# A change to a kernel

A Trainium2 kernel in raw Bass. Each change is traced through the code before it is run; then its result is given, and at the end why.

## The inputs

The reference program's inputs, by name, type and shape:

~~~text
L0_attn_x: float32 [16, 256, 128]
L0_attn_Wq: float32 [128, 128]
L0_attn_bq: float32 [128]
L0_attn_Wk: float32 [128, 128]
L0_attn_bk: float32 [128]
L0_attn_Wv: float32 [128, 128]
L0_attn_bv: float32 [128]
L0_attn_Wo: float32 [128, 128]
L0_attn_bo: float32 [128]
L0_ffn_wqkv: float32 [2, 128, 1536]
L0_ffn_q_scale: float32 [2, 64]
L0_ffn_k_scale: float32 [2, 64]
L0_ffn_wo: float32 [2, 512, 128]
L0_ffn_ln_g: float32 [2, 128]
L0_ffn_ln_b: float32 [2, 128]
L0_ffn_w1: float32 [2, 128, 682]
L0_ffn_b1: float32 [2, 682]
L0_ffn_w2: float32 [2, 341, 128]
L0_ffn_b2: float32 [2, 128]
~~~

## The kernel

This version passes the check below. Parts that the changes do not touch are left out, as marked.

~~~python
from contextlib import ExitStack
import numpy as np
import concourse.bass as bass
from concourse import mybir
F32 = mybir.dt.float32
F32R = mybir.dt.float32r
BF16 = mybir.dt.bfloat16
ALU = mybir.AluOpType
ACT = mybir.ActivationFunctionType
AX = mybir.AxisListType.X
AXY = mybir.AxisListType.XY
P = 128
SEQS, T, C = 16, 256, 128
TILES = T // P
STREAMS = 4
ROUNDS = SEQS // STREAMS
LAYERS = 2
LOCAL_HEADS, LOCAL_D = 8, 64
WINDOW = 64
INNER = LOCAL_HEADS * LOCAL_D
HID = int(C * 4 * 2 / 3)
FULL_HEADS, FULL_D = 16, 8
PAD_D = 32
CHUNKS = INNER // P
HALF = C // 2
HID_ROWS = [min(P, HID - P * n) for n in range((HID + P - 1) // P)]
HC = len(HID_ROWS)
EPS = 1e-5
NORM_FLOOR = 1e-12
MASKED = -1e30
STACKED = (0, 1, 2)
LOW_BLOCK = (1, 2)
FULL_SCALE = float(np.float32(1.0) / np.sqrt(np.float32(FULL_D)))
UNIT = 4
BLOCKS_MAX = 12
SCORE_BANKS = 3
POOL_BANKS = 5
UNITS_KEPT = 2
ROPES = 3
SQUARES = 2
PHASES = [("D", "enter"), ("A", 0), ("D", "mid"), ("A", 1), ("D", "to_full"), ("A", "full"),
          ("D", "from_full"), ("A", 0), ("D", "mid"), ("A", 1), ("D", "leave")]
LEAVE = 10
EARLY = 1
DENSE_LAYER = {"mid": 0, "to_full": 1, "leave": 1}
QKV_LAYER = {"enter": 0, "mid": 1, "from_full": 0}
def is_full(phase):
    return PHASES[phase][1] == "full"
def heads_of(phase):
    return FULL_HEADS if is_full(phase) else LOCAL_HEADS
def units_of(phase):
    return heads_of(phase) // UNIT
# ... lines 53 to 80 left out
PE, ACTE, DVE, POOL = range(4)
# ... lines 82 to 102 left out
URGENT = {"LNH": -0.35, "NORM": -0.15, "LNT": 14.99, "W1": 4.0, "W2": -16.05, "XADD": -2.72, "WO": 16.68, "WOF":
          53.25, "SPLIT": 4.18, "STATE": 38.05, "LNX": 8.51, "X": 0.04, "N": -0.24, "T": -2.46, "V": 14.39, "VAL":
          4.99, "VALF": 2.43, "R": -5.16, "QF": 18.66}
def passes(step):
    kind, _, ph, n = step
    if kind == "S":
        return [(PE, (0.62 if n % 3 else 0.77) if is_full(ph) else 1.06)]
# ... lines 110 to 118 stand in the diff
    if engine == ACTE:
        return {"X": "Exp", "W1": "Gelu"}.get(kind)
    if engine != PE:
        return None
    if kind == "S":
        return "32x128" if is_full(ph) else "64x64"
    if kind == "V":
        return "128x32" if is_full(ph) else "128x64"
    return "128x128"
def unit_of(step):
    kind, s, ph, n = step
    if kind in ("X", "T"):
        n //= banks_of_unit(ph)
    elif kind == "S":
        n = n // 3 if is_full(ph) else n
    return ("N", s, ph, n)
def banks_scored(step):
    _, s, ph, n = step
    return [("X", s, ph, n)] if is_full(ph) else [("X", s, ph, 2 * n), ("X", s, ph, 2 * n + 1)]
# ... lines 138 to 143 stand in the diff
    first = {}
    at = 0
    for turn in turns:
        first[turn] = at
        at += heads_of(turn[1])
    age, lines = {}, {"S": [], "X": [], "N": [], "T": [], "V": []}
    for s, ph in turns:
        n_units, per = units_of(ph), banks_of_unit(ph)
        counts = {"S": n_units * (per if is_full(ph) else 1), "X": n_units * per, "N": n_units, "T": n_units * per, "V": n_units}
        for kind, n in counts.items():
# ... lines 154 to 157 left out
    for s, ph in dense:
# ... lines 159 to 166 left out
    after = {}
    def wait(step, part, other, other_part=-1, more=0.0):
        after.setdefault((step, part), []).append((other, other_part % len(passes(other)), more))
    w2_before = None
    for start, front, back in parts:
# ... lines 172 to 178 left out
        for n, x in enumerate(front):
            age[x] = start + FRONT_AT + FRONT_SHIFT[x[2]] + SPACING * n
            if n and x[0] != "W1":
                wait(x, 0, front[n - 1])
            elif n:
                wait(x, 0, [y for y in front if y[0] == "LNT"][0])
        for n, x in enumerate(back):
            age[x] = start + BACK_AT + BACK_SHIFT[x[2]] + SPACING * n
            wait(x, 0, front[-1])
            if x[0] == "R":
                wait(x, 0, ("Q",) + x[1:])
        s, ph = front[0][1:3]
        if ph == 0 and s >= STREAMS:
            wait(front[0], 0, ("XADD", s - STREAMS, LEAVE, 0), more=STORING)
        elif ph:
            for u in range(units_of(ph - 1)):
                wait(front[0], 0, ("V", s, ph - 1, u))
        if ("S", s, ph + 1, 0) in age:
            for x in back:
                wait(("S", s, ph + 1, 0), 0, x)
                if x[0] == "VAL":
                    wait(("V", s, ph + 1, 0), 0, x, more=SHIFT)
        gates = [x for x in front if x[0] == "W1"]
        if gates:
            if w2_before is not None:
                wait(gates[0], 0, w2_before, 0)
            w2_before = [x for x in front if x[0] == "W2"][0]
            wait(gates[0], 1, gates[-1], 0)
            for x, y in zip(gates[1:], gates):
                wait(x, 1, y, 1)
    banks = lines["X"]
    for x in lines["S"]:
        for y in banks_scored(x):
            wait(y, 0, x)
            if banks.index(y) >= SCORE_BANKS:
                wait(x, 0, banks[banks.index(y) - SCORE_BANKS])
    units = lines["N"]
    earlier_unit = {x: units[g - UNITS_KEPT] for g, x in enumerate(units) if g >= UNITS_KEPT}
    for x in banks:
        wait(unit_of(x), 0, x)
        if unit_of(x) in earlier_unit:
            before = earlier_unit[unit_of(x)]
# ... lines 221 to 232 stand in the diff
        wait(x, 2, ropes[u])
    for x, before in zip(ropes[SQUARES:], ropes):
        wait(x, 1, before, 2)
    for x, before in zip(lines.get("QF", [])[1:], lines.get("QF", [])):
        wait(x, 1, before, 2)
    waiting = [[] for _ in range(4)]
    for line in lines.values():
        for n, x in enumerate(line):
            for part, (engine, _) in enumerate(passes(x)):
                if part:
                    wait(x, part, x, part - 1)
                elif n:
                    wait(x, 0, line[n - 1], 0)
                waiting[engine].append((age[x] - (URGENT.get(x[0], 0.0) if engine != PE else 0.0), x, part))
# ... lines 247 to 249 left out
def lay_out(waiting, after):
# ... lines 251 to 253 left out
    while any(waiting):
        best = None
        for engine in range(4):
            choice = None
            for entry in waiting[engine][:60]:
                _, x, part = entry
# ... lines 260 to 285 left out
        start, engine, entry, bank = best
        _, x, part = entry
# ... lines 288 to 327 left out
ORDER, PE_ORDER, ACT_ORDER, DVE_ORDER, POOL_ORDER, BANK_OF, DONE_AT = lay_out(*plan(
# ... lines 329 to 331 left out
    BANK_OF[_step] = (_n % (POOL_BANKS - 1), None)
_FILLS = [x for x in PE_FIRST if x[0] in POOLED]
for _n, _step in enumerate(_FILLS[POOL_BANKS - 1:]):
    BANK_OF[_step] = (BANK_OF[_step][0], _FILLS[_n])
def served():
    at = {x: DONE_AT[x, 1] for x in ORDER if x[0] == "VAL"}
    at.update({x: DONE_AT[x, 1] for x in ORDER if x[0] == "XADD" and x[2] == LEAVE})
    at.update({x: DONE_AT[x, 0] for x in ORDER if x[0] == "COPY" and x[1] + STREAMS < SEQS})
    return sorted(at, key=lambda x: at[x])
# ... lines 341 to 350 left out
SCORE_NO = {y: n for n, y in enumerate(y for x in PE_ORDER if x[0] == "S" for y in banks_scored(x))}
SCORED_AT = {n: x for x, n in SCORE_NO.items()}
UNIT_NO = {x: n for n, x in enumerate(x for x in DVE_ORDER if x[0] == "N")}
UNIT_AT = {n: x for x, n in UNIT_NO.items()}
def ropes_before(back):
    out = {}
    for order in (PE_FIRST, PE_ORDER):
        ropes = [x for x in order if x[0] == "Q"]
        out.update(zip(ropes[back:], ropes))
    return out
ROPE_BEFORE = ropes_before(ROPES)
SQUARES_BEFORE = ropes_before(SQUARES)
def high_before():
# ... lines 364 to 369 stand in the diff
def unit_before(step):
    return UNIT_AT.get(UNIT_NO[unit_of(step)] - UNITS_KEPT)
def emits(step):
    kind = step[0]
# ... lines 374 to 382 stand in the diff
        "LNX": {"vector_step": 1, "var_ready": 1, "pool_step": 1, "rstd_ready": 1},
        "NORM": {"normed": 1},
        "LNT": {"high_ready": 1, "split_ready": 1},
        "W1": {"gelu_ready": 1, "hidden_ready": 1},
        "W2": {"state_ready": 1},
        "WOF": {"state_ready": 1},
# ... lines 389 to 394 left out
        "R": {"qk_ready": 1},
        "QF": {"high_parts": 1, "stacked": 1},
    }[kind].copy()
    if kind in DENSE:
        out["bank_filled"] = 1
    return out
RELEASES = {"WO": "state_ready", "NORM": "normed", "LNT": "split_ready", "W1": "hidden_ready",
# ... lines 402 to 414 stand in the diff
    for order, names in zip(orders, COUNTED):
        for step in order:
            for name, n in emits(step).items():
                if name in names and n:
                    total[name] += n
# ... lines 420 to 423 left out
def macaron(nc: bass.Bass, a, out):
    with ExitStack() as ctx:
        def sb(name, shape, dt=F32):
            return ctx.enter_context(nc.sbuf_tensor(name, shape, dt))
        def psum(name):
            return ctx.enter_context(nc.psum_tensor(name, [P, 512], F32))
        def sem(name):
            return ctx.enter_context(nc.semaphore(name))
# ... lines 432 to 436 left out
        wf_lo = sb("wf_lo", [P, 3, FULL_HEADS * PAD_D], F32R)
        wo = sb("wo", [P, LAYERS, CHUNKS, C])
        w2 = sb("w2", [P, LAYERS, HC, C])
        wof = sb("wof", [P, CHUNKS, C])
        lng = sb("lng", [P, LAYERS])
        lnb = sb("lnb", [P, LAYERS])
        b1 = sb("b1", [P, LAYERS, 2 * HC])
# ... lines 444 to 449 stand in the diff
        rope = sb("rope", [P, LAYERS, TILES, 2, 2, LOCAL_D])
# ... lines 451 to 457 stand in the diff
        prob_inv = sb("prob_inv", [P, UNITS_KEPT, 8])
        def per_stream(name, shape, dt=F32, streams=range(STREAMS)):
            return [sb(f"{name}{s}", shape, dt) for s in streams]
        x_in = per_stream("x_in", [P, TILES, C])
        x_sb = per_stream("x_sb", [P, TILES, C])
        state = per_stream("state", [P, T + 1])
        normal = per_stream("normal", [P, TILES, C])
        y_t = [x[:].rearrange("p t c -> p (t c)") for x in normal]
        bn = per_stream("bn", [P, TILES, 6])
        mean_var = per_stream("mean_var", [P, TILES, 2])
        var_eps = per_stream("var_eps", [P, TILES])
# ... lines 469 to 472 left out
        sums = sb("sums", [P, ROPES, LOCAL_HEADS])
# ... lines 474 to 486 left out
        with ExitStack() as setup:
            def staged(name, shape):
                return setup.enter_context(nc.sbuf_tensor(name, shape, F32))
# ... lines 490 to 499 left out
        o_full = [x[:].rearrange("p t (c q) -> p (t c) q", q=T) for x in between]
# ... lines 501 to 506 left out
        probs = sb("probs", [P, UNITS_KEPT, BLOCKS_MAX, P])
        turned = sb("turned", [P, UNITS_KEPT, BLOCKS_MAX * P])
        ps_scores = [psum(f"ps_scores{n}") for n in range(SCORE_BANKS)]
        ps_pool = [psum(f"ps_pool{n}") for n in range(POOL_BANKS)]
        ps_fold = ps_pool[POOL_BANKS - 1]
        entry_loaded = sem("entry_loaded")
        w_loaded = sem("w_loaded")
        f_loaded = sem("f_loaded")
# ... lines 515 to 523 left out
        sems = {name: sem(name) for name in TOTAL}
        def count(name, step, back=0):
            if step in NTH_FIRST.get(name, {}):
                return NTH_FIRST[name][step] - back
            return START[name] + NTH[name][step] - back
        def later(name, steps):
            return max(count(name, x) for x in steps)
        block = ctx.enter_context(nc.Block())
        x_dram = a["L0_attn_x"].rearrange("s (t p) c -> s p t c", p=P)
# ... lines 533 to 541 stand in the diff
        @block.sync
        def _(sp):
            def load_x(s):
                sp.dma_start(x_in[s][:], x_dram[s]).then_inc(x_loaded[s], 16)
            for s in range(EARLY):
# ... lines 547 to 551 left out
            with nc.allow_non_contiguous_dma(reason="bias columns, once"):
# ... lines 553 to 566 left out
                for l in range(LAYERS):
# ... lines 568 to 571 left out
                    for m in range(2 * HC):
                        at, rows = w1_cols(m)
# ... lines 574 to 580 left out
                for j in range(P // PAD_D):
                    rows = slice(PAD_D * j, PAD_D * j + FULL_D)
                    for b, name in enumerate(("L0_attn_bq", "L0_attn_bk", "L0_attn_bv")):
                        for part in STACKED if b < 2 else (0,):
                            at = PAD_D * j + FULL_D * part
                            order = "(j c d) -> j d c" if b < 2 else "(c j d) -> j d c"
                            sp.dma_start(biasf[at:at + FULL_D, b, :], a[name].rearrange(order, j=4, d=FULL_D)[j]).then_inc(f_loaded, 16)
                            m += 1
                    sp.dma_start(wof[rows], a["L0_attn_Wo"].rearrange("(c j d) n -> j d c n", j=4, d=FULL_D)[j]).then_inc(f_loaded, 16)
                    m += 1
                assert m == N_FLOADS
            def store(s):
                sp.wait_ge(sems["x_ready"], count("x_ready", ("XADD", s, LEAVE, 0)))
                sp.dma_start(out_dram[s], x_sb[s][:]).then_inc(stored[s], 16)
            def shift(step):
                s, t = step[1], step[3]
                sp.wait_ge(sems["values_ready"], count("values_ready", step))
# ... lines 598 to 600 left out
            def load_next(step):
                sp.wait_ge(sems["x_taken"], count("x_taken", step))
# ... lines 603 to 620 left out
        def _(pool):
            nc.gpsimd.memset(neg_half[:], -0.5)
            nc.gpsimd.memset(ident[:], 0.0).then_inc(cleared, 1)
            pool.wait_ge(cleared, 1)
            n = 1
            def select(t, base, step, chan, op, fill):
                nonlocal n
                nc.gpsimd.affine_select(out=t, in_=t, compare_op=op, fill=fill, base=base,
                                        pattern=[[0, n_] for n_ in t.shape[1:-1]] + [[step, t.shape[-1]]],
                                        channel_multiplier=chan).then_inc(cleared, 1)
                n += 1
                pool.wait_ge(cleared, n)
# ... lines 633 to 637 left out
            nc.gpsimd.memset(wof[:], 0.0).then_inc(pads_cleared, 1)
            def norm_scale(step):
                s = step[1]
                pool.wait_ge(sems["var_ready"], count("var_ready", step))
                nc.gpsimd.tensor_scalar(var_eps[s][:], mean_var[s][:, :, 1], EPS, None, ALU.add).then_inc(sems["pool_step"], 1)
                pool.wait_ge(sems["pool_step"], count("pool_step", step))
                nc.gpsimd.tensor_tensor(rstd[s][:], var_eps[s][:], neg_half[:, 0:TILES], ALU.pow).then_inc(sems["rstd_ready"], 1)
            def rope_join(step):
                u = ROPE_NO[step] % ROPES
                pool.wait_ge(sems["rope_parts"], count("rope_parts", step))
# ... lines 648 to 654 left out
                pool.wait_ge(sems["squares_summed"], count("squares_summed", step))
                nc.gpsimd.tensor_scalar(sums_floor[:, u], sums[:, u], NORM_FLOOR * NORM_FLOOR, None,
                                        ALU.max).then_inc(sems["pool_step"], 1)
                pool.wait_ge(sems["pool_step"], count("pool_step", step, 1))
                nc.gpsimd.tensor_tensor(rnorm[:, u], sums_floor[:, u], neg_half[:], ALU.pow).then_inc(sems["pool_step"], 1)
                if step in ROPE_BEFORE:
                    before = ROPE_BEFORE[step]
                    pool.wait_ge(sems["bank_filled"], count("bank_filled", ("R",) + before[1:]))
                pool.wait_ge(sems["pool_step"], count("pool_step", step))
                nc.gpsimd.tensor_tensor(roped[:, u].rearrange("p (h d) -> p h d", d=LOCAL_D),
                                        joined,
                                        rnorm[:, u].rearrange("p (h o) -> p h o", o=1).to_broadcast([P, LOCAL_HEADS, LOCAL_D]),
                                        ALU.mult).then_inc(sems["rope_ready"], 1)
# ... lines 668 to 675 left out
            nc.gpsimd.memset(ident_b[:], 0.0)
            nc.gpsimd.memset(mask_local[:], 0.0)
            nc.gpsimd.memset(mask_full[:], 0.0).then_inc(cleared, 1)
            n += 1
            pool.wait_ge(cleared, n)
            select(ident_b[:], 0, -1, 1, ALU.not_equal, 1.0)
            for rows in (slice(0, HALF), slice(HALF, P)):
# ... lines 683 to 691 stand in the diff
            assert n == N_CLEARED, n
            for step in POOL_FIRST:
                if step[0] == "Q":
                    take(step)
            for step in POOL_ORDER:
                take(step)
        @block.scalar
        def _(act):
            def exp_scores(step):
                _, s, ph, k = step
                u, bank = UNIT_NO[unit_of(step)] % UNITS_KEPT, ps_scores[SCORE_NO[step] % SCORE_BANKS]
                act.wait_ge(sems["max_ready"], count("max_ready", step))
# ... lines 704 to 709 stand in the diff
                    blocks = [(h, h, 1) for h in range(UNIT)]
                else:
                    blocks = [(UNIT + 2 * h, UNIT + h, 2) for h in (2 * (k % 3) - 2, 2 * (k % 3) - 1)]
                at = 0
                for block, row, wide in blocks:
                    last = nc.scalar.activation(probs[:, u, block:block + wide].rearrange("p b j -> p (b j)"),
                                                bank[:, at:at + P * wide], ACT.Exp, bias=neg_max[:, u, row:row + 1],
                                                accum_out=prob_sum[:, u, row:row + 1])
                    at += P * wide
                last.then_inc(sems["probs_ready"], 1)
            def copy_turned(step):
                _, s, ph, k = step
                u, bank = UNIT_NO[unit_of(step)] % UNITS_KEPT, ps_pool[BANK_OF[step][0]]
                act.wait_ge(sems["probs_turned"], count("probs_turned", step))
                before = unit_before(step)
                if before is not None:
                    act.wait_ge(sems["heads_summed"], count("heads_summed", sums_of(before)))
                if is_full(ph):
                    dst = turned[:, u].rearrange("p (h x) -> p h x", h=UNIT)[:, :, P * (k % 3):P * (k % 3 + 1)]
                    src = bank[:].rearrange("p (h x) -> p h x", h=UNIT)
                else:
                    dst, src = turned[:, u, 4 * P * (k % 2):4 * P * (k % 2 + 1)], bank[:]
                nc.scalar.activation(dst, src, ACT.Copy).then_inc(sems["turned_copied"], 1)
            def copy_heads(step):
                s, ph, m = step[1:]
# ... lines 735 to 742 stand in the diff
            def dense(step):
                kind, s, ph, n = step
                bank = ps_pool[BANK_OF[step][0]]
                act.wait_ge(sems["bank_filled"], count("bank_filled", step))
                if kind == "STATE":
                    nc.scalar.activation(state[s][0:HALF, 0:T], bank[0:HALF, 0:T], ACT.Copy)
                    nc.scalar.activation(state[s][HALF:C, 1:T + 1], bank[HALF:C, 0:T], ACT.Copy).then_inc(sems["state_set"], 1)
                if kind == "LNT":
                    nc.scalar.activation(h_hi[s][:], bank[:, 0:T], ACT.Copy).then_inc(sems["high_ready"], 1)
                if kind == "Q":
                    u = ROPE_NO[step]
                    if step in SQUARES_BEFORE:
                        act.wait_ge(sems["squares_summed"], count("squares_summed", SQUARES_BEFORE[step]))
                    nc.scalar.activation(squares[:, u % SQUARES], bank[:], ACT.Square).then_inc(sems["squares_ready"], 1)
                if kind in ("VAL", "VALF"):
                    nc.scalar.activation(val[s][:, n], bank[:], ACT.Copy).then_inc(sems["values_ready"], 1)
                if kind == "R":
                    dst = (q_t if n % 2 == 0 else k_t)[s]
                    nc.scalar.activation(dst[:, :, P * (n // 2):P * (n // 2 + 1)],
                                         bank[:].rearrange("p (c q) -> p c q", c=CHUNKS), ACT.Copy).then_inc(sems["qk_ready"], 1)
                if kind == "QF":
                    if step in STACKED_BEFORE:
                        act.wait_ge(sems["stacked"], count("stacked", STACKED_BEFORE[step]))
                    w = n // 2
                    for m in range(2):
                        c = 2 * (n % 2) + m
                        last = nc.scalar.activation(high[:, m], bank[:, T * m:T * (m + 1)], ACT.Identity,
                                                    bias=low_bias[:, w, c:c + 1], scale=low_rows[:, w:w + 1])
                    last.then_inc(sems["high_parts"], 1)
                if kind == "W1":
                    l, rows = DENSE_LAYER[PHASES[ph][1]], HID_ROWS[n]
                    nc.scalar.activation(gelu[0:rows, n], bank[0:rows, 0:T], ACT.Gelu,
                                         bias=b1f[0:rows, l, HC + n:HC + n + 1]).then_inc(sems["gelu_ready"], 1)
# ... lines 776 to 788 left out
        def _(dve):
# ... lines 790 to 809 left out
            def prepare(part):
# ... lines 811 to 817 left out
                if part == 1:
                    nc.vector.tensor_copy(w1_hi[:], scaled1[:])
                    for m in range(3):
                        for block in STACKED if m < 2 else (0,):
                            for j in range(UNIT):
                                to = padded[:, m, j::UNIT] if m < 2 else padded[:, m, UNIT * j:UNIT * (j + 1)]
                                of = stagef[:, m, UNIT * FULL_D * j:UNIT * FULL_D * (j + 1)]
# ... lines 825 to 836 left out
                                                 wf_hi[:].bitcast(F32), ALU.subtract))
            def prepare_biases():
                dve.wait_ge(fold_summed, 1)
                for l in range(LAYERS):
                    for m in range(2 * HC):
# ... lines 842 to 847 stand in the diff
                    ones = ident[:].rearrange("p (j r) -> p j r", r=PAD_D)[:, :, FULL_D * block:FULL_D * (block + 1)]
                    last = nc.vector.tensor_reduce(low_rows[:, m:m + 1], ones, AXY, ALU.add, negate=True)
                link(last)
                for m in range(2):
                    last = nc.vector.tensor_scalar(low_bias[:, m], biasf[:, m], low_rows[:, m:m + 1], None, ALU.mult)
                last.then_inc(weights_ready, 1)
                dve.wait_ge(weights_ready, 1)
                dve.wait_ge(cleared, N_CLEARED)
            def row_max(step):
                _, s, ph, k = step
                u, bank = UNIT_NO[unit_of(step)] % UNITS_KEPT, ps_scores[SCORE_NO[step] % SCORE_BANKS]
                dve.wait_ge(sems["scores_ready"], count("scores_ready", scores_of(step)))
# ... lines 860 to 864 left out
                else:
                    at = UNIT + 2 * (k % 3 - 1)
                    dst, src = neg_max[:, u, at:at + 2], bank[:].rearrange("p (h j) -> p h j", h=2)
                nc.vector.tensor_reduce(dst, src, AX, ALU.max, negate=True).then_inc(sems["max_ready"], 1)
            def scale_probs(step):
                _, s, ph, n = step
# ... lines 871 to 884 stand in the diff
                    last = nc.vector.bn_stats(bn[s][:, t], source[t])
                last.then_inc(sems["vector_step"], 1)
                dve.wait_ge(sems["vector_step"], count("vector_step", step))
                for t in range(TILES):
                    last = nc.vector.bn_aggr(mean_var[s][:, t], bn[s][:, t])
                last.then_inc(sems["var_ready"], 1)
            def normalise(step, source):
                s = step[1]
                dve.wait_ge(sems["rstd_ready"], count("rstd_ready", last_step({"LNH", "LNX"}, step)))
# ... lines 894 to 896 left out
                last.then_inc(sems["normed"], 1)
            def add_to_state(s, bank, dst, bias):
# ... lines 899 to 906 left out
                last.then_inc(sems["state_ready"], 1)
            def dense(step):
# ... lines 909 to 911 left out
                if kind == "COPY":
# ... lines 913 to 915 left out
                    nc.vector.tensor_copy(x_sb[s][:], x_in[s][:]).then_inc(sems["x_taken"], 1)
                elif kind == "LNX":
                    before = last_step({"XADD", "COPY"}, step)
                    name = "x_taken" if before[0] == "COPY" else "x_ready"
                    dve.wait_ge(sems[name], count(name, before))
                    layer_norm(step, [x_sb[s][:, t] for t in range(TILES)])
                elif kind == "NORM":
                    before = last_step({"LNH", "LNX"}, step)
# ... lines 924 to 928 left out
                elif kind == "SPLIT":
                    if last_step({"STATE", "W2"}, step)[0] == "STATE":
                        dve.wait_ge(sems["state_set"], count("state_set", last_step({"STATE"}, step)))
                    else:
                        dve.wait_ge(sems["state_ready"], count("state_ready", last_step({"W2"}, step)))
                    nc.vector.tensor_copy(h_hi[s][:], state[s][:, 0:T]).then_inc(sems["vector_step"], 1)
                    dve.wait_ge(sems["vector_step"], count("vector_step", step))
                    nc.vector.tensor_tensor(h_lo[s][:], state[s][:, 0:T], h_hi[s][:].bitcast(F32),
                                            ALU.subtract).then_inc(sems["split_ready"], 1)
                elif kind == "LNT":
                    dve.wait_ge(sems["high_ready"], count("high_ready", step))
                    nc.vector.tensor_tensor(h_lo[s][:], bank[:, 0:T], h_hi[s][:].bitcast(F32),
                                            ALU.subtract).then_inc(sems["split_ready"], 1)
                elif kind == "Q":
                    u, t, m = ROPE_NO[step], n // 2, n % 2
                    table = rope[:, QKV_LAYER[what], t]
                    dve.wait_ge(sems["squares_ready"], count("squares_ready", step))
                    if step in ROPE_BEFORE:
                        dve.wait_ge(sems["rope_ready"], count("rope_ready", ROPE_BEFORE[step]))
                    square, u = u % SQUARES, u % ROPES
                    nc.vector.tensor_tensor(parts[:, u].rearrange("p o (h d) -> p o h d", d=LOCAL_D),
# ... lines 950 to 952 left out
                                            ALU.mult).then_inc(sems["rope_parts"], 1)
                    nc.vector.tensor_reduce(sums[:, u], squares[:, square].rearrange("p (h d) -> p h d", d=LOCAL_D), AX,
                                            ALU.add).then_inc(sems["squares_summed"], 1)
                elif kind == "QF":
                    dst, w = (stacked_q, stacked_k)[n // 2], n // 2
                    dve.wait_ge(sems["high_parts"], count("high_parts", step))
# ... lines 959 to 964 left out
                elif kind == "W1":
                    l, rows = DENSE_LAYER[what], HID_ROWS[n]
                    dve.wait_ge(sems["gelu_ready"], count("gelu_ready", step))
                    nc.vector.scalar_tensor_tensor(out=hidden[0:rows, n], in0=bank[0:rows, T:2 * T],
                                                   scalar=b1f[0:rows, l, n:n + 1], in1=gelu[0:rows, n],
                                                   op0=ALU.add, op1=ALU.mult).then_inc(sems["hidden_ready"], 1)
                else:
                    dve.wait_ge(sems["bank_filled"], count("bank_filled", step))
# ... lines 973 to 979 left out
                    if kind == "WOF":
                        nc.vector.tensor_scalar(y_t[s], bank[:, 0:T], bof[:, 0:1], None, ALU.add).then_inc(sems["state_ready"], 1)
                    if kind == "XADD":
                        nc.vector.scalar_tensor_tensor(out=x_sb[s][:].rearrange("p t c -> p (t c)"), in0=bank[:, 0:T],
                                                       scalar=1.0 if what == "from_full" else 0.5,
                                                       in1=x_sb[s][:].rearrange("p t c -> p (t c)"),
                                                       op0=ALU.mult, op1=ALU.add).then_inc(sems["x_ready"], 1)
# ... lines 987 to 999 left out
            for part in range(projections - 1, 4):
                prepare(part)
            prepare_biases()
            for step in DVE_ORDER:
                if step[0] == "X":
# ... lines 1005 to 1010 stand in the diff
        def _(pe):
            def split_matmul(dst, hi, lo, w_hi, w_lo, moving_weights):
                for n, (h, w) in enumerate(((hi, w_hi), (lo, w_hi), (hi, w_lo))):
                    lhs, rhs = (h, w) if moving_weights else (w, h)
                    last = nc.tensor.matmul(dst, lhs, rhs, start=(n == 0), stop=(n == 2))
                return last
            def scores(step):
                _, s, ph, n = step
                if n == 0 and is_full(ph):
                    pe.wait_ge(sems["stacked"], later("stacked", [("QF", s, ph - 1, k) for k in range(4)]))
                elif n == 0:
                    pe.wait_ge(sems["qk_ready"], later("qk_ready", [("R", s, ph - 1, k) for k in range(4)]))
                emptied = [SCORED_AT[SCORE_NO[x] - SCORE_BANKS] for x in banks_scored(step) if SCORE_NO[x] >= SCORE_BANKS]
                if emptied:
                    pe.wait_ge(sems["probs_ready"], later("probs_ready", emptied))
                banks = [ps_scores[SCORE_NO[x] % SCORE_BANKS] for x in banks_scored(step)]
# ... lines 1027 to 1039 stand in the diff
                    for odd, bank in enumerate(banks):
                        rows = slice(HALF * odd, HALF * (odd + 1))
                        nc.tensor.matmul(bank[HALF * half:HALF * (half + 1), :], ident_b[rows, rows],
                                         mask_local[rows, half].rearrange("p (o t) j -> p o t j", o=1).to_broadcast(
                                             [HALF, 2, TILES, P]), start=True, stop=False, skip_group_check=True)
                for c in range(2):
                    for t in range(TILES):
                        for half in range(2):
                            w = 2 * t + half
                            j0 = WINDOW if w == 0 else 0
                            at = P * (TILES * c + t)
                            for odd, bank in enumerate(banks):
                                rows = slice(LOCAL_D * odd, LOCAL_D * (odd + 1))
                                last = nc.tensor.matmul(bank[HALF * half:HALF * (half + 1), at + j0:at + P],
                                                        q_t[s][rows, 2 * n + c, WINDOW * w:WINDOW * (w + 1)],
                                                        k_t[s][rows, 2 * n + c, WINDOW * (w - 1) + j0:WINDOW * (w + 1)],
                                                        start=False, stop=True, skip_group_check=True)
                last.then_inc(sems["scores_ready"], 1)
            def bank_for(step, name=None, needed=None):
                bank, before = BANK_OF[step]
# ... lines 1060 to 1066 stand in the diff
                    pe.wait_ge(sems[emptied], count(emptied, before))
                if name is not None:
                    pe.wait_ge(sems[name], later(name, needed))
                return ps_pool[bank]
            def turn(step):
# ... lines 1072 to 1081 stand in the diff
                last.then_inc(sems["probs_turned"], 1)
            def values(step):
                _, s, ph, m = step
                full = is_full(ph)
                u = UNIT_NO[unit_of(step)] % UNITS_KEPT
                bank = bank_for(step, "turned_copied", turned_for(step))
                if m == 0:
                    pe.wait_ge(sems["values_ready"], later("values_ready", [("VALF" if full else "VAL", s, ph - 1, t) for t in range(TILES)]))
# ... lines 1090 to 1095 stand in the diff
                            last = nc.tensor.matmul(bank[at:at + PAD_D, P * t:T], val[s][:, t, PAD_D * (UNIT * m + h):PAD_D * (UNIT * m + h + 1)],
                                                    turned[:, u, of:of + T - P * t], start=(t == 0), stop=(t == TILES - 1),
                                                    skip_group_check=True)
                else:
                    for w in range(T // WINDOW):
                        of_window = val[s][:, w // 2] if w % 2 else between[s][:, w // 2]
                        for c in range(2):
                            for odd in range(2):
                                at, h = LOCAL_D * odd, UNIT * m + 2 * c + odd
                                q0 = P * (4 * c + 2 * odd + w // 2) + WINDOW * (w % 2)
                                last = nc.tensor.matmul(bank[at:at + LOCAL_D, T * c + WINDOW * w:T * c + WINDOW * (w + 1)],
                                                        of_window[:, LOCAL_D * h:LOCAL_D * (h + 1)],
                                                        turned[:, u, q0:q0 + WINDOW], start=True, stop=True)
                last.then_inc(sems["heads_summed"], 1)
            def dense(step):
                kind, s, ph, n = step
# ... lines 1112 to 1118 stand in the diff
                    name, needed = "normed", [last_step({"NORM"}, step)]
                if kind == "XADD":
                    name, needed = "state_ready", [last_step({"W2", "WOF"}, step)]
                if kind in ("W1", "Q", "VAL", "QF", "VALF"):
                    name, needed = "split_ready", [last_step({"SPLIT", "LNT"}, step)]
                if kind == "W2":
                    name, needed = "hidden_ready", [("W1", s, ph, k) for k in range(HC)]
# ... lines 1126 to 1140 left out
                if kind == "W1":
                    l = DENSE_LAYER[what]
                    for m, at0 in ((HC + n, 0), (n, T)):
                        at, rows = w1_cols(m)
# ... lines 1145 to 1164 left out
                if kind == "R":
                    pe.wait_ge(sems["rope_ready"], count("rope_ready", ("Q",) + step[1:]))
# ... lines 1167 to 1173 left out
                    pe.wait_ge(entry_ready, 1)
                dense(step)
            pe.wait_ge(w_loaded, 16 * N_WLOADS)
            for l in range(LAYERS):
                for m in range(2 * HC):
# ... lines 1179 to 1184 stand in the diff
            for name in ALL_DONE:
                if START[name]:
                    pe.wait_ge(sems[name], START[name])
            for step in PE_ORDER:
                if step[0] == "S":
# ... lines 1190 to 1226 left out
~~~

## The check

Each version is built for the chip and then run in the instruction-level simulator with its race detector on. The run must end, and the outputs must be finite and agree with the reference within bounds. A version can fail by a data race, a semaphore race, a deadlock, NaN or inf, wrong values, a read of memory that it has not written, or a refusal by the build. The simulator fills memory that was never written with NaN and refuses most reads of bytes that still belong to an earlier tile. The race detector takes semaphore waits and drains, with what follows from them, as order. Queue order serves between TensorE's matmuls and transposes, except in the row-tile case below; on another engine it does not order a compute instruction's write after an earlier compute instruction's read, whatever the distance. It also counts as data races, when nothing orders them, two engines on one PSUM bank and 32-partition quadrant, reads included; two matmuls from different row tiles of one tiling mode into one bank and quadrant; and two Pool instructions in which different Q7 cores both read or both write the same 16 partitions, the cores being counted from each operand's start partition. A wait on an engine's compute instruction covers its earlier compute instructions. Most reads of SBUF or PSUM bytes last written under another tensor's name are refused, padding included.

## Change 1, to the kernel above

~~~diff
--- before.py
+++ after.py
@@ -110,9 +110,9 @@
     if kind == "X":
         return [(DVE, 0.6), (ACTE, 0.93 if is_full(ph) and n % 3 else 1.4)]
     if kind == "N":
-        return [(DVE, 2.06 if is_full(ph) else 1.48)]
+        return [(DVE, 0.1 if is_full(ph) else 1.48)]
     if kind == "V":
-        return [(PE, 0.65 if is_full(ph) else 0.93), (ACTE, 0.38 if is_full(ph) else 0.5)]
+        return [(PE, 1.0), (ACTE, 0.27), (DVE, 0.4)] if is_full(ph) else [(PE, 0.93), (ACTE, 0.5)]
     return PASSES[kind]
 def setting(step, engine):
     kind, _, ph, _ = step
@@ -138,6 +138,9 @@
 def turned_for(step):
     _, s, ph, m = step
     return [("T", s, ph, banks_of_unit(ph) * m + k) for k in range(banks_of_unit(ph))]
+def exps_turned(step):
+    _, s, ph, k = step
+    return [("X", s, ph, k)] if k % 3 == 0 else [("X", s, ph, k - k % 3 + j) for j in (1, 2)]
 def sums_of(unit):
     return ("V",) + unit[1:]
 def plan(turns, dense):
@@ -221,12 +224,18 @@
             for y in turned_for(before):
                 wait(x, 1, y, 0)
     for x in lines["T"]:
-        wait(x, 0, unit_of(x))
+        if is_full(x[2]):
+            for y in exps_turned(x):
+                wait(x, 0, y)
+        else:
+            wait(x, 0, unit_of(x))
         if unit_of(x) in earlier_unit:
             wait(x, 1, sums_of(earlier_unit[unit_of(x)]), 0)
     for x in lines["V"]:
         for y in turned_for(x):
             wait(x, 0, y)
+        if is_full(x[2]):
+            wait(x, 0, ("N",) + x[1:])
     ropes = [x for _, _, back in parts for x in back if x[0] == "Q"]
     for u, x in enumerate(ropes[ROPES:]):
         wait(x, 3, ("R",) + ropes[u][1:], 0)
@@ -364,6 +373,10 @@
     stacks = [x for x in PE_ORDER if x[0] == "QF"]
     return dict(zip(stacks[1:], stacks))
 STACKED_BEFORE = high_before()
+def inverse_before():
+    sums = [x for x in ACT_ORDER if x[0] == "V" and is_full(x[2])]
+    return dict(zip(sums[1:], sums))
+INVERSE_BEFORE = inverse_before()
 def scores_of(step):
     _, s, ph, k = step
     return ("S", s, ph, k if is_full(ph) else k // 2)
@@ -374,9 +387,10 @@
     out = {
         "S": {"scores_ready": 1},
         "X": {"max_ready": 1, "probs_ready": 1},
-        "N": {"vector_step": 1, "probs_scaled": 1},
+        "N": {"inverse_ready": 1} if is_full(step[2]) else {"vector_step": 1, "probs_scaled": 1},
         "T": {"probs_turned": 1, "turned_copied": 1},
-        "V": {"heads_summed": 1, "heads_copied": 1},
+        "V": {"heads_summed": 1, "inverse_copied": 1, "heads_scaled": 1} if is_full(step[2]) else
+        {"heads_summed": 1, "heads_copied": 1},
         "COPY": {"x_taken": 1},
         "WO": {"state_ready": 1},
         "LNH": {"vector_step": 1, "var_ready": 1, "pool_step": 1, "rstd_ready": 1},
@@ -402,13 +416,15 @@
             "W2": "state_ready", "WOF": "state_ready", "XADD": "x_ready", "STATE": "state_set",
             "Q": "rope_parts", "VAL": "values_ready", "VALF": "values_ready", "R": "qk_ready",
             "QF": "stacked", "T": "turned_copied", "V": "heads_copied"}
+def releases(step):
+    return "heads_scaled" if step[0] == "V" and is_full(step[2]) else RELEASES[step[0]]
 COUNTED = (("scores_ready", "probs_turned", "heads_summed", "bank_filled"),
-           ("probs_ready", "turned_copied", "heads_copied", "state_set", "high_ready", "squares_ready",
+           ("probs_ready", "turned_copied", "heads_copied", "inverse_copied", "state_set", "high_ready", "squares_ready",
             "values_ready", "qk_ready", "gelu_ready", "high_parts"),
-           ("max_ready", "vector_step", "probs_scaled", "x_taken", "state_ready", "var_ready", "normed",
+           ("max_ready", "vector_step", "probs_scaled", "inverse_ready", "heads_scaled", "x_taken", "state_ready", "var_ready", "normed",
             "split_ready", "hidden_ready", "x_ready", "squares_summed", "rope_parts", "stacked"),
            ("rstd_ready", "pool_step", "rope_ready"))
-ALL_DONE = ("probs_ready", "turned_copied", "heads_copied", "state_set", "values_ready", "qk_ready", "state_ready",
+ALL_DONE = ("probs_ready", "turned_copied", "heads_copied", "heads_scaled", "state_set", "values_ready", "qk_ready", "state_ready",
             "normed", "split_ready", "hidden_ready", "x_ready", "rope_parts", "stacked")
 def tally(orders):
     total, nth = {name: 0 for names in COUNTED for name in names}, {}
@@ -444,6 +460,7 @@
         b1f = sb("b1f", [P, LAYERS, 2 * HC])
         b2 = sb("b2", [P, LAYERS])
         bof = sb("bof", [P, 1])
+        inverse = sb("inverse", [P, T])
         biasf = sb("biasf", [P, 3, CHUNKS])
         low_rows = sb("low_rows", [P, 2])
         low_bias = sb("low_bias", [P, 2, CHUNKS])
@@ -451,7 +468,7 @@
         ident = sb("ident", [P, P])
         ident_b = sb("ident_b", [P, P], BF16)
         mask_local = sb("mask_local", [P, 2, TILES, P], BF16)
-        mask_full = sb("mask_full", [P, 2, 4, P], BF16)
+        mask_full = sb("mask_full", [P, 1, P], BF16)
         neg_half = sb("neg_half", [P, LOCAL_HEADS])
         neg_max = sb("neg_max", [P, UNITS_KEPT, 8])
         prob_sum = sb("prob_sum", [P, UNITS_KEPT, 8])
@@ -533,9 +550,10 @@
         out_dram = out.rearrange("s (t p) c -> s p t c", p=P)
         N_WLOADS = -1 + 2 * LAYERS + 3 + LAYERS * (3 + 2 * HC) + 4
         N_FLOADS = (2 * len(STACKED) + 2) * P // PAD_D
-        N_CLEARED = 12
+        N_CLEARED = 10
         LOCAL_PHASES = [ph for ph in range(1, LEAVE) if ph % 2 and not is_full(ph)]
         SHIFTS = 3 * 16
+        FOLD_V = 2 * HC * LAYERS
         def w1_cols(n):
             at = P * (n % HC) + (HID if n >= HC else 0)
             return at, HID_ROWS[n % HC]
@@ -683,9 +701,7 @@
                 both = mask_local[rows].rearrange("p o b j -> p (o b) j")
                 select(both, 0, 1, -1, ALU.is_ge, MASKED)
                 select(both, WINDOW, -1, 1, ALU.is_ge, MASKED)
-            select(mask_full[:, 0], 0, -1, 1, ALU.is_ge, MASKED)
-            for block in (1, 3):
-                select(mask_full[:, 1, block], 0, -1, 1, ALU.is_ge, MASKED)
+            select(mask_full[:], 0, -1, 1, ALU.is_ge, MASKED)
             last = nc.gpsimd.memset(mask_local[:, 0, 0, 0:WINDOW], MASKED)
             last.then_inc(cleared, 1)
             n += 1
@@ -704,6 +720,8 @@
                 before = unit_before(step)
                 if before is not None:
                     act.wait_ge(sems["probs_turned"], later("probs_turned", turned_for(before)))
+                    if is_full(before[2]):
+                        act.wait_ge(sems["inverse_ready"], count("inverse_ready", before))
                 if not is_full(ph):
                     blocks = [(4 * c + 2 * (k % 2) + t, 4 * c + 2 * (k % 2) + t, 1) for c in range(2) for t in range(TILES)]
                 elif k % 3 == 0:
@@ -735,8 +753,9 @@
                 bank = ps_pool[BANK_OF[step][0]]
                 act.wait_ge(sems["heads_summed"], count("heads_summed", step))
                 if is_full(ph):
-                    nc.scalar.activation(o_full[s][:, m], bank[:, 0:T], ACT.Identity,
-                                         bias=biasf[:, 2, m:m + 1]).then_inc(sems["heads_copied"], 1)
+                    if step in INVERSE_BEFORE:
+                        act.wait_ge(sems["heads_scaled"], count("heads_scaled", INVERSE_BEFORE[step]))
+                    nc.scalar.activation(inverse[:], bank[:, T:2 * T], ACT.Copy).then_inc(sems["inverse_copied"], 1)
                 else:
                     nc.scalar.activation(o_t[s][:, 2 * m:2 * m + 2], bank[:].rearrange("p (c q) -> p c q", c=2),
                                          ACT.Copy).then_inc(sems["heads_copied"], 1)
@@ -842,6 +861,7 @@
                         rows = w1_cols(m)[1]
                         nc.vector.tensor_tensor(b1f[0:rows, l, m:m + 1], b1[0:rows, l, m:m + 1],
                                                 ps_fold[0:rows, 2 * HC * l + m:2 * HC * l + m + 1], ALU.add)
+                nc.vector.tensor_tensor(bof[:], bof[:], ps_fold[:, FOLD_V:FOLD_V + 1], ALU.add)
                 dve.wait_ge(f_loaded, 16 * N_FLOADS)
                 nc.vector.tensor_scalar(biasf[:, 0], biasf[:, 0], FULL_SCALE, None, ALU.mult)
                 for m, block in enumerate(LOW_BLOCK):
@@ -871,14 +891,22 @@
                 u = UNIT_NO[step] % UNITS_KEPT
                 of_unit = [("X", s, ph, banks_of_unit(ph) * n + k) for k in range(banks_of_unit(ph))]
                 dve.wait_ge(sems["probs_ready"], later("probs_ready", of_unit))
+                if is_full(ph):
+                    before = unit_before(step)
+                    if before is not None and is_full(before[2]):
+                        dve.wait_ge(sems["heads_summed"], count("heads_summed", sums_of(before)))
+                    nc.vector.reciprocal(prob_inv[:, u], prob_sum[:, u]).then_inc(sems["inverse_ready"], 1)
+                    return
                 nc.vector.reciprocal(prob_inv[:, u], prob_sum[:, u]).then_inc(sems["vector_step"], 1)
                 dve.wait_ge(sems["vector_step"], count("vector_step", step))
-                groups = [(0, 8, 1, 0)] if not is_full(ph) else [(0, UNIT, 1, 0), (UNIT, UNIT, 2, UNIT)]
-                for block, rows, wide, row in groups:
-                    of = probs[:, u, block:block + rows * wide].rearrange("p (r w) j -> p r (w j)", w=wide)
-                    inv = prob_inv[:, u, row:row + rows].rearrange("p (r o) -> p r o", o=1).to_broadcast([P, rows, P * wide])
-                    last = nc.vector.tensor_tensor(of, of, inv, ALU.mult)
-                last.then_inc(sems["probs_scaled"], 1)
+                nc.vector.tensor_tensor(probs[:, u, 0:8], probs[:, u, 0:8],
+                                        prob_inv[:, u].rearrange("p (r o) -> p r o", o=1).to_broadcast([P, 8, P]),
+                                        ALU.mult).then_inc(sems["probs_scaled"], 1)
+            def scale_heads(step):
+                _, s, ph, m = step
+                bank = ps_pool[BANK_OF[step][0]]
+                dve.wait_ge(sems["inverse_copied"], count("inverse_copied", step))
+                nc.vector.tensor_tensor(o_full[s][:, m], bank[:, 0:T], inverse[:], ALU.mult).then_inc(sems["heads_scaled"], 1)
             def layer_norm(step, source):
                 s = step[1]
                 for t in range(TILES):
@@ -1005,6 +1033,8 @@
                     row_max(step)
                 elif step[0] == "N":
                     scale_probs(step)
+                elif step[0] == "V":
+                    scale_heads(step)
                 else:
                     dense(step)
         @block.tensor
@@ -1027,13 +1057,18 @@
                 if is_full(ph):
                     u, kind = n // 3, n % 3
                     rows, bank = slice(PAD_D * u, PAD_D * (u + 1)), banks[0]
-                    nc.tensor.matmul(bank[:], ident_b[:], mask_full[:, min(kind, 1)].rearrange("p b j -> p (b j)"),
-                                     start=True, stop=False, skip_group_check=True)
+                    if kind == 0:
+                        nc.tensor.matmul(bank[:], ident_b[:], mask_full[:].to_broadcast([P, UNIT, P]), start=True, stop=False,
+                                         skip_group_check=True)
                     for at, h in enumerate(range(UNIT) if kind == 0 else (2 * kind - 2, 2 * kind - 1)):
                         keys = T if kind else P
                         q = stacked_q[s][rows, h, P:T] if kind else stacked_q[s][rows, h, 0:P]
                         last = nc.tensor.matmul(bank[:, keys * at:keys * (at + 1)], q, stacked_k[s][rows, h, 0:keys],
-                                                start=False, stop=True, skip_group_check=True)
+                                                start=kind > 0, stop=kind == 0, skip_group_check=True)
+                    if kind:
+                        last = nc.tensor.matmul(bank[:].rearrange("p (h j) -> p h j", h=2)[:, :, P:T], ident_b[:],
+                                                mask_full[:].to_broadcast([P, 2, P]), start=False, stop=True,
+                                                skip_group_check=True)
                     last.then_inc(sems["scores_ready"], 1)
                     return
                 for half in range(2):
@@ -1060,7 +1095,7 @@
                 if before is not None:
                     if before[0] == "LNH":
                         before = ("NORM",) + before[1:]
-                    emptied = RELEASES[before[0]]
+                    emptied = releases(before)
                     if emptied == name:
                         pe.wait_ge(sems[name], later(name, [before] + needed))
                         return ps_pool[bank]
@@ -1072,10 +1107,11 @@
                 _, s, ph, k = step
                 u = UNIT_NO[unit_of(step)] % UNITS_KEPT
                 bank = bank_for(step)
-                pe.wait_ge(sems["probs_scaled"], count("probs_scaled", unit_of(step)))
                 if is_full(ph):
+                    pe.wait_ge(sems["probs_ready"], later("probs_ready", exps_turned(step)))
                     blocks = [h if k % 3 == 0 else UNIT + 2 * h + k % 3 - 1 for h in range(UNIT)]
                 else:
+                    pe.wait_ge(sems["probs_scaled"], count("probs_scaled", unit_of(step)))
                     blocks = [4 * (k % 2) + n for n in range(4)]
                 for n, block in enumerate(blocks):
                     last = nc.tensor.transpose(bank[:, P * n:P * (n + 1)], probs[:, u, block], ident[:])
@@ -1090,6 +1126,12 @@
                     if not full:
                         pe.wait_ge(shifted[s], SHIFTS * (s // STREAMS * len(LOCAL_PHASES) + LOCAL_PHASES.index(ph) + 1))
                 if full:
+                    pe.wait_ge(sems["inverse_ready"], count("inverse_ready", ("N",) + step[1:]))
+                    for t in range(TILES):
+                        for h in range(UNIT):
+                            at, row = PAD_D * h, UNIT * t + h
+                            nc.tensor.matmul(bank[at:at + PAD_D, T + P * t:T + P * (t + 1)],
+                                                prob_inv[:, u, row:row + 1].to_broadcast([P, PAD_D]), ident[:], start=True, stop=True)
                     for t in range(TILES):
                         for h in range(UNIT):
                             at, of = PAD_D * h, 3 * P * h + T * t
@@ -1112,7 +1154,8 @@
                 what = PHASES[ph][1]
                 name, needed = None, None
                 if kind in ("WO", "WOF"):
-                    name, needed = "heads_copied", [("V", s, ph - 1, k) for k in range(units_of(ph - 1))]
+                    name = "heads_copied" if kind == "WO" else "heads_scaled"
+                    needed = [("V", s, ph - 1, k) for k in range(units_of(ph - 1))]
                 if kind == "LNH":
                     name, needed = "state_ready", [last_step({"WO"}, step)]
                 if kind in ("LNT", "STATE"):
@@ -1179,6 +1222,10 @@
                     at, rows = w1_cols(m)
                     last = nc.tensor.matmul(ps_fold[0:rows, 2 * HC * l + m:2 * HC * l + m + 1], stage1[:, l, at:at + rows],
                                             lnb[:, l:l + 1], start=True, stop=True)
+            pe.wait_ge(f_loaded, 16 * N_FLOADS)
+            for c in range(CHUNKS):
+                last = nc.tensor.matmul(ps_fold[:, FOLD_V:FOLD_V + 1], wof[:, c], biasf[:, 2, c:c + 1],
+                                        start=(c == 0), stop=(c == CHUNKS - 1))
             last.then_inc(fold_summed, 1)
             pe.wait_ge(weights_ready, 1)
             pe.wait_ge(cleared, N_CLEARED)
~~~

### Trace

1. Hunks in order.
- `passes`: modelled times; a full V gains a DVE part.
- `exps_turned`: new helper mapping a T bank to its X steps.
- `plan`: full T waits on exps, and full V waits on N.
- `INVERSE_BEFORE`: chains full V steps in `ACT_ORDER`.
- `emits`, `releases`, `COUNTED`, `ALL_DONE`: new `inverse_ready`, `inverse_copied`, `heads_scaled`.
- SBUF: new `inverse` [128, 256]; `mask_full` shrinks to [128, 1, 128] bf16.
- `N_CLEARED` 12 to 10; `FOLD_V`.
- Pool: one mask select in place of three.
- `exp_scores`: an added `inverse_ready` wait.
- `copy_heads`: full case copies columns T:2T to `inverse`.
- `prepare_biases`: `bof` gains `ps_fold[:, FOLD_V]`.
- `scale_probs` and `scale_heads`: full probabilities stay unscaled, and heads are scaled instead.
- PE scores: mask first for kind 0, last for kinds 1 and 2, on `ps_scores`.
- `bank_for`, `turn`, `values`, `dense`: new waits, plus eight small matmuls into columns T:2T of the V bank.
- PE setup: folds the value bias through `wof`.

2. Counts. The selects went from 1 + 2 to 1, so 12 - 3 + 1 = 10, which agrees with `N_CLEARED = 10`. Per partition, `mask_full` drops from 2048 to 256 bytes and `inverse` adds 1024, so space shrinks. HID is 341 and HC is 3, so `FOLD_V` is 12; the b1 fold uses columns 0 to 11. No overlap.

3. Is `select(mask_full[:], ...)` well formed? `t.shape[1:-1]` is [1], giving pattern [[0, 1], [-1, 128]]. One lower-triangular block results, broadcast over heads by the middle dim of size 1.

4. Bias fold. Does PE read loaded data? `pe.wait_ge(f_loaded, 16 * N_FLOADS)` precedes the two accumulating matmuls; the increment of `fold_summed` now sits on the last of them. DVE waits `fold_summed` before reading column 12. DVE changes `biasf[:, 0]`, not `[:, 2]`. A normalised softmax passes the value bias through unchanged, so adding Wo^T·bias to `bof` is sound arithmetic. The pad rows' clearing of `biasf` is in left-out lines.

5. Full turn. For k%3 = 0, blocks 0 to 3 come from X bank 0. For k%3 = 1, blocks 4, 6, 8, 10 are written by X banks 1 and 2 (blocks 4 and 6, then 8 and 10). `exps_turned` returns exactly banks 1 and 2, and `probs_ready` is waited for the later of them. Closed.

6. `prob_sum` reuse. The exps of unit g+2 rewrite slot u. A full predecessor is covered by `act.wait_ge(sems["inverse_ready"], count("inverse_ready", before))`. A local predecessor's reciprocal precedes `probs_scaled`, which PE awaited before `probs_turned`.

7. `prob_inv` reuse. PE now reads it in full V. A full N waits on `heads_summed` of the full unit two back. The local branch has no such line: `nc.vector.reciprocal(prob_inv[:, u], prob_sum[:, u])` follows only `probs_ready`, whose exps awaited `probs_turned` and `inverse_ready` of `before`. Could a local unit overwrite a full unit's inverses before V reads them? The write is ordered only if V(before) precedes that unit's last S in PE order, or if its `scale_heads` precedes N in DVE order. Those orders come from `lay_out`, much of which is left out. This stays a possible data race.

8. Value bank. In `values`, eight matmuls with `start=True` write columns 256 to 511, four quadrants by two tiles. Each writes the 32 columns of the stationary broadcast, so the result is `prob_inv[q]` repeated over 32 rows. Then the t = 0 value matmuls start and clear bits for the whole bank in their quadrant; t = 1 accumulates on columns 128 to 255 whose bits t = 0 set. The inverse columns keep their data and get no later add. Correct.

9. `inverse` buffer. ACT waits `heads_scaled` of the previous full V before rewriting it. `scale_heads` waits `inverse_copied`, reads one PSUM and one SBUF operand, which VectorE allows, and releases the bank by `heads_scaled`. `bank_for` uses `releases(before)`, and WOF waits on `heads_scaled`. ACT and DVE accesses to the bank follow one another by semaphores. Closed.

10. Full scores, kind 0. The mask is issued first with `start=True` over 512 columns; four score matmuls follow with `start=False` (kind > 0 is false) and add. Right.

11. Full scores, kind 1, heads at = 0 and at = 1, keys = 256. The score line now has `start=kind>0`, which is True for both.
- Head 0 writes `bank[:, 0:256]`: bits of the bank cleared, then columns 0 to 255 set.
- Head 1 writes `bank[:, 256:512]` with `start=True`. Both outputs lie in one 2 KiB bank and all four quadrants. The Trainium skill, on PSUM, states that a `first_mm` matmul clears the bits over the whole bank on the quadrants it writes, keeping the data. Columns 0 to 255 now hold head 0's scores with clear bits; 256 to 511 are set.
- The mask matmul writes columns 128 to 255 and 384 to 511 with `start=False`.

Is it an add for both? For head 1 the bits are set, so it adds. For head 0 the bits at 128 to 255 are clear, so it overwrites: q·k is replaced by 0 or -1e30.

12. Does a line rescue this? No matmul between head 1 and the mask sets head 0's bits again. `skip_group_check=True` silences a group check and does not alter the bits. Kind 2 does the same for its first head. So two of four heads per full unit have their second tile's diagonal key block scored 0 under the mask. The row maximum, exp and sum stay finite, so no NaN follows; the softmax weights are wrong for rows 128 to 255. They feed V, WOF and the rest, in every sequence.

13. Score-bank order across shapes: row tiles of 32 followed by a 128-row mask are different tiling modes, so the race rule for one mode does not apply. `scores_ready` sits on the mask, the last matmul.

14. Ranking. The lost score block occurs on every schedule and yields finite wrong outputs. The `prob_inv` overwrite of step 7 would be met earlier as a data race, but only if hidden orders allow it. The forecast is wrong values.

Verdict before the run: it gives wrong values (chance of passing: 10 in 100).

### Result

The version failed with a data race.

~~~text
RaceCondition: Single-core race (core 0)
READ(prob_inv) without proper synchronization with prior op WRITE(prob_inv) which is DVE instruction #541, but this READ is only synchronized with DVE instructions through #537.
Prior Instruction I-11400 : DVE Reciprocal wait:S[probs_ready]>=82 out=[dt.float32@prob_inv_set:[[16, 128], [1, 8]]] in=[dt.float32@prob_sum_set:[[16, 128], [1, 8]]]  update:S[vector_step]++1
Current Instruction I-18611 :  PE Matmult wait:S[inverse_ready]>=15 out=[dt.float32@ps_pool3_set+256:[[512, 32], [1, 128]]] in=[dt.float32@ident_set:[[128, 128], [1, 128]], dt.float32@prob_inv_set:[[16, 128], [0, 32]]] start_tensor_calc=True stop_tensor_calc=True tile_size=(128, 32) tile_position=(0, 0) 
~~~

## Why change 1 failed

Another version passed the same check. Against the failing version:

~~~diff
--- before.py
+++ after.py
@@ -36,6 +36,7 @@
 SCORE_BANKS = 3
 POOL_BANKS = 5
 UNITS_KEPT = 2
+INVERSES = 4
 ROPES = 3
 SQUARES = 2
 PHASES = [("D", "enter"), ("A", 0), ("D", "mid"), ("A", 1), ("D", "to_full"), ("A", "full"),
@@ -217,6 +218,12 @@
                 wait(x, 0, banks[banks.index(y) - SCORE_BANKS])
     units = lines["N"]
     earlier_unit = {x: units[g - UNITS_KEPT] for g, x in enumerate(units) if g >= UNITS_KEPT}
+    for x, before in zip(units[INVERSES:], units):
+        if is_full(before[2]):
+            wait(x, 0, sums_of(before), 0)
+    inverses = [x for x in lines["V"] if is_full(x[2])]
+    for x, before in zip(inverses[1:], inverses):
+        wait(x, 1, before, 2)
     for x in banks:
         wait(unit_of(x), 0, x)
         if unit_of(x) in earlier_unit:
@@ -472,7 +479,7 @@
         neg_half = sb("neg_half", [P, LOCAL_HEADS])
         neg_max = sb("neg_max", [P, UNITS_KEPT, 8])
         prob_sum = sb("prob_sum", [P, UNITS_KEPT, 8])
-        prob_inv = sb("prob_inv", [P, UNITS_KEPT, 8])
+        prob_inv = sb("prob_inv", [P, INVERSES, 8])
         def per_stream(name, shape, dt=F32, streams=range(STREAMS)):
             return [sb(f"{name}{s}", shape, dt) for s in streams]
         x_in = per_stream("x_in", [P, TILES, C])
@@ -891,16 +898,17 @@
                 u = UNIT_NO[step] % UNITS_KEPT
                 of_unit = [("X", s, ph, banks_of_unit(ph) * n + k) for k in range(banks_of_unit(ph))]
                 dve.wait_ge(sems["probs_ready"], later("probs_ready", of_unit))
+                i = UNIT_NO[step] % INVERSES
+                before = UNIT_AT.get(UNIT_NO[step] - INVERSES)
+                if before is not None and is_full(before[2]):
+                    dve.wait_ge(sems["heads_summed"], count("heads_summed", sums_of(before)))
                 if is_full(ph):
-                    before = unit_before(step)
-                    if before is not None and is_full(before[2]):
-                        dve.wait_ge(sems["heads_summed"], count("heads_summed", sums_of(before)))
-                    nc.vector.reciprocal(prob_inv[:, u], prob_sum[:, u]).then_inc(sems["inverse_ready"], 1)
+                    nc.vector.reciprocal(prob_inv[:, i], prob_sum[:, u]).then_inc(sems["inverse_ready"], 1)
                     return
-                nc.vector.reciprocal(prob_inv[:, u], prob_sum[:, u]).then_inc(sems["vector_step"], 1)
+                nc.vector.reciprocal(prob_inv[:, i], prob_sum[:, u]).then_inc(sems["vector_step"], 1)
                 dve.wait_ge(sems["vector_step"], count("vector_step", step))
                 nc.vector.tensor_tensor(probs[:, u, 0:8], probs[:, u, 0:8],
-                                        prob_inv[:, u].rearrange("p (r o) -> p r o", o=1).to_broadcast([P, 8, P]),
+                                        prob_inv[:, i].rearrange("p (r o) -> p r o", o=1).to_broadcast([P, 8, P]),
                                         ALU.mult).then_inc(sems["probs_scaled"], 1)
             def scale_heads(step):
                 _, s, ph, m = step
@@ -1126,12 +1134,14 @@
                     if not full:
                         pe.wait_ge(shifted[s], SHIFTS * (s // STREAMS * len(LOCAL_PHASES) + LOCAL_PHASES.index(ph) + 1))
                 if full:
+                    i = UNIT_NO[unit_of(step)] % INVERSES
                     pe.wait_ge(sems["inverse_ready"], count("inverse_ready", ("N",) + step[1:]))
                     for t in range(TILES):
                         for h in range(UNIT):
                             at, row = PAD_D * h, UNIT * t + h
                             nc.tensor.matmul(bank[at:at + PAD_D, T + P * t:T + P * (t + 1)],
-                                                prob_inv[:, u, row:row + 1].to_broadcast([P, PAD_D]), ident[:], start=True, stop=True)
+                                             prob_inv[:, i, row:row + 1].to_broadcast([P, PAD_D]), ident[:],
+                                             start=True, stop=True)
                     for t in range(TILES):
                         for h in range(UNIT):
                             at, of = PAD_D * h, 3 * P * h + T * t
~~~

The Reciprocal in the message increments `vector_step`, so it is a local unit's N. The PE matmul waits `inverse_ready` >= 15 and reads `prob_inv` as a broadcast [128, 32], so it is a full V. Both share a slot through `u`, `UNIT_NO[...] % UNITS_KEPT`; likely the local unit comes two after the full one.

The failing full branch waits on `heads_summed`. The local line `nc.vector.reciprocal(prob_inv[:, u], prob_sum[:, u])` does not. Its exps wait for `probs_turned` and `inverse_ready` of the earlier unit, which say nothing about V. DVE can therefore refill the slot at #541, while V's wait covers DVE only through #537.

The original kernel was safe because only DVE read `prob_inv`: `probs_scaled` led to the turn, `probs_turned` to the exps, and `probs_ready` to the next reciprocal.

The repair gives `prob_inv` four slots and makes both branches wait on `heads_summed` when the unit four back is full. The first added `plan` edge puts that dependence into the schedule. The wait orders read before overwrite, so it is a cure. A chip could be harmed too: the Trainium skill's overview calls unsynchronised access by independent engines a real hazard, and V could use another unit's inverses (not run).

The trace in hindsight. Step 7 found the pair, then stopped at "a possible data race", and step 14 ranked it second. The assumption was that the layout's order might protect it. The printed text gave reason to rank it first: no printed `wait` edge for a local N names V, `scale_probs` gives the `heads_summed` wait only under `if is_full(ph)`, and full T no longer waits for N. The detector counts semaphore order. The "only if" of step 7 is too narrow: a wait that DVE takes before that N on any PE step after V, such as `bank_filled` in `dense`, would also order the write. Step 4 miscounts: `CHUNKS` is 512 // 128, so the value-bias fold issues four accumulating matmuls, not two; its conclusion is unaffected.

Steps 11 and 12 predicted wrong values from `start=kind > 0`. The passing version keeps those score lines and passed, so the check did not expose that effect. This does not disprove the Trainium skill's PSUM rule that `first_mm` clears a whole bank's bits. By that rule the chip would lose head 0's block in the passing version too; not run, and the pass settles nothing there.

To carry over. When a change lets another engine read a buffer that one engine used to write and read alone, check every branch that refills the slot, including branches the change leaves alone, for a wait on the new reader.
